# A change to a kernel

A Trainium2 kernel in raw Bass. Each change is traced through the code before it is run; then its result is given, and at the end why.

## The inputs

From the reference program:

~~~python
kernel_name = 'mk_prb_d2_jaxref_r8_1b3f9f'
~~~

The reference program's inputs, by name, type and shape:

~~~text
L0_attn_seq: float32 [4, 256, 256]
L0_attn_w_norm: float32 [256]
L0_attn_w_qkv: float32 [256, 6144]
L0_attn_w_out: float32 [2048, 256]
L0_attn_pm: float32 [2, 32, 16, 64]
L0_ffn_weight: float32 [256, 256]
L0_ffn_bias: float32 [256]
L0_ffn_ln_gamma: float32 [256]
L0_ffn_ln_beta: float32 [256]
L1_attn_w_qkv: float32 [2560, 256]
L1_attn_w_o: float32 [256, 2048]
L1_ffn_w_fc: float32 [1024, 256]
L1_ffn_w_proj: float32 [256, 1024]
~~~

## The kernel

This version passes the check below. Parts that the changes do not touch are left out, as marked.

~~~python
from contextlib import ExitStack
import numpy as np
import concourse.bass as bass
from concourse import mybir
F32 = mybir.dt.float32
F32R = mybir.dt.float32r
BF16 = mybir.dt.bfloat16
ALU = mybir.AluOpType
ACT = mybir.ActivationFunctionType
AX = mybir.AxisListType
P = 128
B, SEQ, DIM = 4, 256, 256
KC = DIM // P
H, DH = 32, 64
HKV = 4
HG = H // HKV
# ... lines 17 to 26 left out
ITS = B * HKV
UNITS = 6
C_ID, C_MASK, C_EVEN, C_ONE, C_QC, C_QS, C_KC, C_KS = (P * i for i in range(8))
C_ALL = 8 * P
def constants():
# ... lines 32 to 37 left out
    inv = (1.0 / np.float32(THETA) ** (np.arange(0, DH, 2, dtype=np.float32) / np.float32(DH))).astype(np.float32)
    for t in range(2):
# ... lines 40 to 43 left out
        at = DH * t
        c[:, C_QC + at:C_QC + at + DH] = cc * np.float32(DH ** -0.5)
        c[:, C_QS + at:C_QS + at + DH] = ss * np.float32(DH ** -0.5)
        c[:, C_KC + at:C_KC + at + DH] = cc
        c[:, C_KS + at:C_KS + at + DH] = ss
# ... lines 49 to 55 left out
assert len(ORDER) % RING == 0
UNIT = {key: n for n, key in enumerate(ORDER)}
RELEASES = {"yT0": "act", "ffn0T": "act", "wq0T": "act", "score0": "dve", "qkvT": "dve", "probT0": "act",
            "out0": "dve", "fcT": "act", "projT": "act", "yT1": "dve"}
HI = {u: sum(w in ("qkvT", "yT1") for w, _ in ORDER[:n + 1]) for u, n in UNIT.items()}
def released(engine, n):
    return sum(RELEASES[what] == engine for what, _ in ORDER[:n + 1])
def build(nc, seq, w_qkv0, w_out0, pm, w_ffn0, bias0, w_qkv1, w_o1, w_fc, w_proj, vec, const, out):
    with ExitStack() as ctx:
        def sb(name, shape, dt=F32):
            return ctx.enter_context(nc.sbuf_tensor(name, shape, dt))
        def sem(name):
            return ctx.enter_context(nc.semaphore(name))
        bank = [ctx.enter_context(nc.psum_tensor(f"bank{i}", [P, 512], F32)) for i in range(8)]
        cst = sb("cst", [P, C_ALL])
        ident = cst[:, C_ID:C_ID + P]
        ident_b = sb("ident_b", [P, P], BF16)
        mask_b = sb("mask_b", [P, 4, P], BF16)
        x = sb("x", [P, B, 2, DIM])
        stats = sb("stats", [P, 8, 6])
        mv = sb("mv", [P, 8, 2])
        tok = sb("tok", [P, 5, 8])
        fstat = sb("fstat", [P, 8, 12])
        fmv = sb("fmv", [P, 8, 2])
        ffac = sb("ffac", [P, 8, 8])
        vecs = sb("vecs", [P, 3, KC])
        neg_half = sb("neg_half", [P, 2, 8])
        wsum = sb("wsum", [P, 4])
        wscale = sb("wscale", [P, 4])
# ... lines 85 to 92 stand in the diff
            ends[0] = max(ends[0], offset + 4 * int(np.prod(shape[1:])))
            return nc.alloc_sbuf_tensor_at(name, shape, dt, offset=base + offset)
        K = 1024
        y0 = at("y0", 0, [P, B, 2, DIM])
        qkvT = [at(f"qkvT_{w}", 20 * K * i, [P, KC, QKV1], F32R) for i, w in enumerate(("hi", "lo"))]
        xT = [at(f"xT_{w}", 40 * K + 8 * K * i, [P, KC, B * SEQ], F32R) for i, w in enumerate(("hi", "lo"))]
        fcT = at("fcT", 56 * K, [P, KC, FF], F32R)
        projT = at("projT", 64 * K, [P, FF // P, DIM], F32R)
        woT = [at(f"woT_{w}", 72 * K + 16 * K * i, [P, HC, DIM], F32R) for i, w in enumerate(("hi", "lo"))]
# ... lines 102 to 104 left out
        xrT = at("xrT", 83 * K, [P, KC, B * P])
        wout0 = at("wout0", 88 * K, [P, HC, DIM])
        wq0 = at("wq0", 104 * K, [P, KC, H * DH])
        y1 = at("y1", 104 * K, [P, B, 2, DIM])
        ffn_h = [at(f"ffn_h{t}", k * K, [P, FF]) for t, k in enumerate((104, 112, 108, 116, 120, 124, 128, 132))]
# ... lines 110 to 116 stand in the diff
        xb = [at(f"xb_{w}", 136 * K + 2 * K * i, [P, 4, P], F32R) for i, w in enumerate(("hi", "lo"))]
# ... lines 118 to 125 stand in the diff
        rope_a = at("rope_a", 164 * K, [P, 2, 512])
# ... lines 127 to 132 stand in the diff
        wq0T = at("wq0T", 140 * K, [P, 4, 512])
        m0 = at("m0", 148 * K, [2 * H + 1, DIM])
# ... lines 135 to 141 stand in the diff
        filled = sem("filled")
        rel = {"act": sem("rel_act"), "dve": sem("rel_dve")}
        full_done, x_hi = sem("full_done"), sem("x_hi")
        hi_done = sem("hi_done")
        root_in, root_out = sem("root_in"), sem("root_out")
        const_done = sem("const_done")
        y0_done, y1_done = sem("y0_done"), sem("y1_done")
        sum_in, sum_out = sem("sum_in"), sem("sum_out")
        tern0, tern_fc, tern_proj = sem("tern0"), sem("tern_fc"), sem("tern_proj")
        lo0_done = sem("lo0_done")
        zeroed, pm_full, blk_done = sem("zeroed"), sem("pm_full"), sem("blk_done")
        gT_done, g_T = sem("gT_done"), sem("g_T")
        g_mm, g_done, m_full, m_done = sem("g_mm"), sem("g_done"), sem("m_full"), sem("m_done")
        e_in, e_out, prob0 = sem("e_in"), sem("e_out"), sem("prob0")
        f_fac, f_fc, f_gelu, f_norm, f_y, f_T, f_hi, f_lo, f_out, f_add = (
            sem("f_" + n) for n in ("fac", "fc", "gelu", "norm", "y", "T", "hi", "lo", "out", "add"))
        sh_full, sh_hi, sh_done = sem("sh_full"), sem("sh_hi"), sem("sh_done")
        xb_done = sem("xb_done")
# ... lines 160 to 178 stand in the diff
                iteration(it, 1, INNER)
                iteration(it + 1, 0, INNER)
            iteration(ITS - 1, 1, LAST)
        def unit_heads(u):
            return (4, 4 * u, P) if u < 2 else (2, 2 * (u - 2), 2 * P)
# ... lines 184 to 188 left out
        PROJECT_STEPS = {7: ("q0", "q1"), 8: ("kv",)}
        TURN_STEPS = {9: ("qT0", "qT1"), 10: ("qT2", "qT3"), 11: ("kT",)}
# ... lines 191 to 197 left out
        def _(sp):
# ... lines 199 to 203 left out
            piece = H * DH // WQ0_PIECES
# ... lines 205 to 217 left out
            for b, w in ((7, "wo0"), (6, "wo1")):
                sp.wait_ge(free[b], place(w, ITS, AFTER)[1] + 1)
# ... lines 220 to 222 left out
        def _(act):
            act.dma_start(vecs[:, :, :], vec).then_inc(ld["vec"], 16)
            act.dma_start(m0[2 * H:2 * H + 1, :], bias0.rearrange("(a n) -> a n", a=1)).then_inc(ld["bias"], 16)
# ... lines 226 to 229 left out
            act.wait_ge(zeroed, 3)
            act.wait_ge(pm_full, 1)
            ps = bank[6][:, 0:4 * H].rearrange("p (w j c s) -> p w s c j", w=2, j=2, s=2)
            for w, blk in enumerate((blk_k, blk_v)):
                own = blk[:, :].rearrange("p (c n) -> p c n", n=68)
                for s in range(2):
                    rows = slice(DH * s, DH * s + DH)
                    ins = nc.scalar.activation(own[rows, :, 2 * s:2 * s + 2], ps[rows, w, s, :, :], ACT.Copy)
            ins.then_inc(blk_done, 1)
            for j in range(HC // 2):
# ... lines 240 to 242 left out
                nc.scalar.activation(wq0T[:, j % 4, :], ps[:, :], ACT.Copy).then_inc(rel["act"], 1)
            act.wait_ge(ld["vec"], 16)
            for b in range(B):
                ps = unit("yT0", b)[:, :].rearrange("p (k t) -> p k t", k=KC)
                for k in range(KC):
                    ins = nc.scalar.activation(yT_full[:, b, 256 * k:256 * k + 256], ps[:, k, :], ACT.Identity,
                                               bias=vecs[:, 1, k:k + 1], scale=vecs[:, 0, k:k + 1])
# ... lines 250 to 256 left out
            nc.scalar.activation(ffn0T[:, :, :], ps[:, :].rearrange("p (k n) -> p k n", k=KC),
                                 ACT.Identity, bias=neg_magic[:, 0:1]).then_inc(rel["act"], 1)
            def fc_T(j):
                ps = unit("fcT", j)
                nc.scalar.activation(fcT[:, :, 256 * j:256 * j + 256], ps[:, :].rearrange("p (k n) -> p k n", k=KC),
                                     ACT.Identity, bias=neg_magic[:, 0:1]).then_inc(rel["act"], 1)
# ... lines 263 to 265 left out
            nc.scalar.activation(small[:, 1, :], small[:, 0, :], ACT.Exp).then_inc(e_out, 1)
            def qkv_hi(j):
                ps = unit("qkvT", j)
                nc.scalar.activation(qkvT[0][:, :, 256 * j:256 * j + 256], ps[:, :].rearrange("p (k n) -> p k n", k=KC),
                                     ACT.Copy).then_inc(hi_done, 1)
# ... lines 271 to 276 left out
            for what, j in ORDER[UNIT[("fcT", 2)]:UNIT[("yT1", 2)]]:
                if what == "fcT":
                    fc_T(j)
                elif what == "projT":
                    ps = unit("projT", j)
                    nc.scalar.activation(projT[:, 2 * j:2 * j + 2, :], ps[:, :].rearrange("p (k n) -> p k n", k=2),
                                         ACT.Identity, bias=neg_magic[:, 0:1]).then_inc(rel["act"], 1)
                elif what == "probT0":
                    ps = unit("probT0")
                    nc.scalar.activation(probT0[0:2 * H, :], ps[0:2 * H, :], ACT.Copy).then_inc(rel["act"], 1)
                elif what == "qkvT":
                    qkv_hi(j)
                elif what == "yT1":
                    y1_hi(j)
            def hi_lo_T(what, it, kind, par):
                b, n = place(what, it, kind)
                act.wait_ge(full[b], n + 1)
                if what == "kT":
                    dst = kT[par][:, :, :]
                    src = bank[b][:, :].rearrange("p (s t) -> p s t", s=2)
                else:
                    j = int(what[2])
                    c, h = j // 2, 4 * (j % 2)
                    dst = qT[par][:, h:h + 4, P * c:P * c + P]
                    src = bank[b][:, :].rearrange("p (h t) -> p h t", h=4)
                nc.scalar.activation(dst, src, ACT.Copy).then_inc(free[b], 1)
# ... lines 303 to 308 left out
            def hidden_hi(t, half):
                if 0 <= t < TILES:
                    act.wait_ge(f_T, 2 * t + half + 1)
                    nc.scalar.activation(hT[t % 2][0][:, 4 * half:4 * half + 4, :],
                                         bank[4][:, :].rearrange("p (k n) -> p k n", k=4),
                                         ACT.Copy).then_inc(f_hi, 1)
            def hidden_y(t):
                act.wait_ge(f_norm, t + 1)
                nc.scalar.activation(ffn_h[t][:, :], ffn_h[t][:, :], ACT.Identity, bias=ffac[:, t, 4:5],
                                     scale=ffac[:, t, 3:4]).then_inc(f_y, 1)
            act.wait_ge(f_fac, 1)
            for step in range(STEPS):
# ... lines 321 to 329 left out
                for n in SHADE_STEPS.get(step, ()):
                    act.wait_ge(sh_full, n + 1)
                    (hi, _), src = shade_places(n)
                    nc.scalar.activation(hi, src, ACT.Copy).then_inc(sh_hi, 1)
                for what in TURN_STEPS.get(step, ()):
                    hi_lo_T(what, -1, BEFORE, 0)
            def probs(it, u, par, kind):
                n = it * UNITS + u
                if u >= 3 or kind != FIRST:
                    act.wait_ge(t_full, n - 2)
                act.wait_ge(s_max, n + 1)
                heads, h, wide = unit_heads(u)
# ... lines 342 to 386 stand in the diff
            pool.memset(blk_v[:, :], 0.0).then_inc(zeroed, 1)
# ... lines 388 to 394 stand in the diff
                pool.tensor_tensor(a, a, neg_half[:, 0:a.shape[1], 0:a.shape[2]], ALU.pow).then_inc(root_out, 1)
            def own(ins, n):
                ins.then_inc(s_pool, 1)
                pool.wait_ge(s_pool, n)
            root(tok[:, 0:1, :], 1)
# ... lines 400 to 403 left out
            def sequence(it):
                for s in range(2):
                    ins = pool.tensor_copy(xb[s][:, :, :].rearrange("p (k c) t -> p k (c t)", k=KC),
                                           xT[s][:, :, bass.ds((it // HKV) * SEQ, SEQ)])
                ins.then_inc(xb_done, 1)
            def queries(it, kind, n):
                for c in range(2):
                    b, m = place(f"q{c}", it, kind)
                    pool.wait_ge(free[b], m + 1)
# ... lines 413 to 422 stand in the diff
                    own(pool.tensor_tensor(terms[0], *terms, ALU.add), n + c + 1)
                    pool.tensor_tensor(lo, terms[0], hi, ALU.subtract).then_inc(qn_done, 1)
            def keys(it, kind, n):
                b, m = place("kv", it, kind)
                pool.wait_ge(free[b], m + 1)
                k1, k2 = rope_k[:, 0, :, :], rope_k[:, 1, :, :]
                for w in range(2):
                    pool.tensor_tensor(k_nat[:, 0, :, w, :].bitcast(F32R), k1, k2, ALU.add)
                own(pool.tensor_tensor(k1, k1, k2, ALU.add), n + 3)
# ... lines 432 to 439 stand in the diff
            for step in range(TILES + 1):
                if step >= 1:
                    root(ffac[:, step - 1:step, 1:2], step + B + 2)
                if step == 4:
                    pool.wait_ge(sh_done, SHADE_QKV)
                    pool.wait_ge(rel["dve"], released("dve", UNIT[("yT1", 0)]))
                    sequence(0)
            prepare(-1, BEFORE, 0, True)
            prepare(0, FIRST, OWN, True)
# ... lines 449 to 454 stand in the diff
            def link(ins):
                count[0] += 1
                ins.then_inc(s_dve, 1)
                dve.wait_ge(s_dve, count[0])
            def ask(dst, src, eps):
                dve.tensor_scalar(dst, src, eps, None, ALU.add).then_inc(root_in, 1)
# ... lines 461 to 481 left out
            dve.tensor_scalar(rc, var, 1.0 + EPS_LN, EPS_LN * EPS_LN, ALU.mult, ALU.add).then_inc(root_in, 1)
            link(dve.tensor_scalar(ms, var, EPS_LN, None, ALU.add))
            link(dve.reciprocal(ms, ms))
            link(dve.tensor_tensor(ms, ms, var, ALU.mult))
            link(dve.tensor_scalar(c, ms, EPS_LN, None, ALU.add))
            link(dve.reciprocal(c, c))
            link(dve.tensor_scalar(ms, ms, EPS_RMS, None, ALU.add))
            dve.tensor_tensor(f1, ms, c, ALU.mult).then_inc(root_in, 1)
            for n, (name, w) in enumerate((("ffn0", nat_ffn0), ("fc", nat_fc))):
# ... lines 491 to 493 left out
            for t in range(8):
                ins = dve.tensor_scalar(y0[:, t // 2, t % 2, :], x[:, t // 2, t % 2, :], mean[:, t:t + 1], rc[:, t:t + 1],
                                        ALU.subtract, ALU.mult)
                if t % 2:
                    ins.then_inc(y0_done, 1)
            def ternary(w, inverse):
                link(dve.tensor_scalar(w, w, inverse, 1.0, ALU.mult, ALU.min))
# ... lines 501 to 506 left out
            dve.tensor_scalar(winv[:, 0:1], bank[7][:, 0:1], 1.0 / (DIM * DIM), 1e-5, ALU.mult, ALU.add)
            link(dve.tensor_scalar(wscale[:, 1:3], bank[7][:, 1:3], 1.0 / (DIM * FF), None, ALU.mult))
            link(dve.tensor_scalar(winv[:, 1:3], wscale[:, 1:3], EPS_BIT, None, ALU.add))
            link(dve.reciprocal(winv[:, 0:3], winv[:, 0:3]))
# ... lines 511 to 513 left out
            for b in range(B):
# ... lines 515 to 519 left out
                dve.tensor_tensor(xT[1][:, :, at], whole, xT[0][:, :, at].bitcast(F32), ALU.subtract).then_inc(lo0_done, 1)
# ... lines 521 to 543 left out
            def qkv_lo(j):
# ... lines 545 to 547 left out
                dve.tensor_tensor(qkvT[1][:, :, at], ps[:, :].rearrange("p (k n) -> p k n", k=KC),
                                  qkvT[0][:, :, at].bitcast(F32), ALU.subtract).then_inc(rel["dve"], 1)
# ... lines 550 to 563 left out
            for what, b in ORDER[UNIT[("out0", 0)]:UNIT[("yT1", 2)]]:
# ... lines 565 to 568 left out
                else:
# ... lines 570 to 574 left out
                    own = slice(2 * b, 2 * b + 2)
                    link(dve.tensor_scalar(r[:, own], var[:, own], EPS_LN, None, ALU.add))
                    link(dve.reciprocal(ms[:, own], r[:, own]))
                    link(dve.tensor_tensor(ms[:, own], ms[:, own], var[:, own], ALU.mult))
# ... lines 579 to 583 left out
            link(dve.reciprocal(f1, ms))
            link(dve.tensor_tensor(f1, f1, ms, ALU.mult))
            link(dve.tensor_tensor(c, c, f1, ALU.mult))
            dve.tensor_scalar(ffac[:, :, 0], c, wscale[:, 1:2], None, ALU.mult).then_inc(f_fac, 1)
            def hidden_stats(t):
# ... lines 589 to 594 left out
                link(dve.reciprocal(ffac[:, t, 2:3], fv))
                link(dve.tensor_tensor(ffac[:, t, 2:3], ffac[:, t, 2:3], fv, ALU.mult))
            def hidden_factors(t):
                dve.wait_ge(root_out, t + B + 3)
                link(dve.tensor_scalar(ffac[:, t, 3:4], ffac[:, t, 1:2], ffac[:, t, 2:3], wscale[:, 2:3], ALU.mult, ALU.mult))
                dve.tensor_scalar(ffac[:, t, 4:5], ffac[:, t, 3:4], fmv[:, t, 0:1], -1.0, ALU.mult, ALU.mult).then_inc(f_norm, 1)
            def hidden_lo(t, half):
                dve.wait_ge(f_hi, 2 * t + half + 1)
                dve.tensor_tensor(hT[t % 2][1][:, 4 * half:4 * half + 4, :], bank[4][:, :].rearrange("p (k n) -> p k n", k=4),
                                  hT[t % 2][0][:, 4 * half:4 * half + 4, :].bitcast(F32), ALU.subtract).then_inc(f_lo, 1)
# ... lines 605 to 608 left out
            def rope_q(c, it, kind):
                b, n = place(f"q{c}", it, kind)
                dve.wait_ge(full[b], n + 1)
                if kind != BEFORE:
                    dve.wait_ge(qn_done, it * 2 + c + 1)
                q = bank[b][:, :].rearrange("p (h s d) -> p h s d", h=HG, s=2)
                cos = cst[:, C_QC + DH * c:C_QC + DH * c + DH].rearrange("p (a n) -> p a n", a=1).to_broadcast([P, HG, DH])
                sin = cst[:, C_QS + DH * c:C_QS + DH * c + DH].rearrange("p (a s d) -> p a s d", a=1, s=2)
                dve.tensor_tensor(rope_a[:, c, :].rearrange("p (h d) -> p h d", h=HG),
                                  bank[b][:, :].rearrange("p (h d) -> p h d", h=HG), cos, ALU.mult)
                b4 = rope_b[:, c, :].rearrange("p (h s d) -> p h s d", h=HG, s=2)
                for s in range(2):
                    ins = dve.tensor_tensor(b4[:, :, s, :], q[:, :, 1 - s, :],
                                            sin[:, :, s, :].to_broadcast([P, HG, DH // 2]), ALU.mult)
                ins.then_inc(free[b], 1)
            def rope_kv(it, kind, par):
                b, n = place("kv", it, kind)
                dve.wait_ge(full[b], n + 1)
                if kind != BEFORE:
                    dve.wait_ge(kn_done, it + 1)
# ... lines 629 to 640 stand in the diff
                    y1_lo(2)
                    y1_lo(3)
                if 0 <= t < TILES:
                    hidden_lo(t, 0)
# ... lines 645 to 652 left out
                for n in SHADE_STEPS.get(step, ()):
                    dve.wait_ge(sh_hi, n + 1)
                    (hi, lo), src = shade_places(n)
                    dve.tensor_tensor(lo, src, hi.bitcast(F32), ALU.subtract).then_inc(sh_done, 1)
                if step == min(PROJECT_STEPS):
                    dve.wait_ge(ld["rope"], 16)
                for what in PROJECT_STEPS.get(step, ()):
                    if what == "kv":
                        rope_kv(-1, BEFORE, 0)
                    else:
                        rope_q(int(what[1]), -1, BEFORE)
            def maxima(it, u, par):
                dve.wait_ge(s_full, it * UNITS + u + 1)
                heads, h, _ = unit_heads(u)
# ... lines 667 to 718 stand in the diff
        def _(pe):
            def ring(what, j=0):
                n = UNIT[(what, j)]
                if n >= RING:
# ... lines 723 to 725 left out
            def transposes(ps, blocks):
                for j, a in enumerate(blocks):
                    ins = pe.transpose(ps[:, P * j:P * j + P], a, ident)
                return ins
# ... lines 730 to 732 left out
            for w in range(2):
                for j in range(2):
                    col = (2 * w + j) * H
                    ins = pe.transpose(bank[6][:, col:col + H], pmn[:, w, j, :, :].rearrange("p a d -> p (a d)"), cst[0:H, C_ID:C_ID + H])
# ... lines 737 to 797 left out
            pe.wait_ge(ld["bias"], 16)
            def out_0(b):
# ... lines 800 to 802 left out
                for e in range(2):
# ... lines 804 to 806 left out
                    for k in range(KC):
                        for s in range(2):
                            col = SEQ * b + P * e
# ... lines 810 to 824 left out
            def fc(t):
                if t >= 2:
                    pe.wait_ge(f_gelu, t - 1)
                col = SEQ * (t // 2) + t % 2
# ... lines 829 to 862 left out
            W = [(0, 0), (1, 0), (0, 1)]
            def group_cols(w, k, it, what):
# ... lines 865 to 867 left out
                kv = w[:, k, H * DH:QKV1].rearrange("p (w n) -> p w n", w=2)
                return kv[:, :, bass.ds(g * DH, DH)]
            def project_q(c, it, kind):
                b, n = place(f"q{c}", it, kind)
                if n > 0 or kind == INNER:
                    pe.wait_ge(free[b], n)
# ... lines 874 to 876 left out
                for s, w in W:
# ... lines 878 to 880 left out
                ins.then_inc(full[b], 1)
            def project_kv(it, kind):
                b, n = place("kv", it, kind)
                pe.wait_ge(free[b], n)
                for c in range(2):
                    i = 0
                    for s, w in W:
                        for k in range(KC):
                            ins = pe.matmul(bank[b][:, P * c:P * c + P].rearrange("p (w d) -> p w d", w=2), xb[s][:, 2 * k + c, :],
                                            group_cols(qkvT[w], k, it, "kv"), start=i == 0, stop=i == 5)
                            i += 1
                ins.then_inc(full[b], 1)
            def turn(what, it, kind):
                b, n = place(what, it, kind)
                pe.wait_ge(free[b], n)
                if what == "kT":
                    pe.wait_ge(kn_done, it + 2)
                    blocks = [k_nat[:, s, c, :, :].rearrange("p w d -> p (w d)") for s in range(2) for c in range(2)]
                else:
                    j = int(what[2])
                    c, h = j // 2, 4 * (j % 2)
                    pe.wait_ge(qn_done, it * 2 + 2 + c + 1)
                    blocks = [q_nat[:, c, h + i, :, :].rearrange("p s d -> p (s d)") for i in range(4)]
                transposes(bank[b], blocks).then_inc(full[b], 1)
            pe.wait_ge(rel["act"], released("act", len(ORDER) - 1))
            pe.wait_ge(rel["dve"], released("dve", UNIT[("yT1", 1)]))
            for step in range(STEPS):
# ... lines 908 to 921 left out
                for n in SHADE_STEPS.get(step, ()):
                    shade_T(n)
                for what in PROJECT_STEPS.get(step, ()):
                    if what == "kv":
                        project_kv(-1, BEFORE)
                    else:
                        pe.wait_ge(sh_done, len(SHADE))
                        project_q(int(what[1]), -1, BEFORE)
                for what in TURN_STEPS.get(step, ()):
                    turn(what, -1, BEFORE)
# ... lines 932 to 938 stand in the diff
                    pe.wait_ge(f_gelu, TILES)
                ps = bank[u % 2]
                heads, h, keys = unit_heads(u)
                c = 1 if u >= 2 else 0
                for j in range(heads):
                    for s in range(2):
                        pe.matmul(ps[:, keys * j:keys * j + keys], qT[par][:, h + j, P * c:P * c + P], kT[par][:, s, 0:keys],
                                  start=j == 0 and s == 0, stop=False, skip_group_check=True)
                diag = ps[:, :].rearrange("p (h k) -> p h k", h=heads)[:, :, P * c:P * c + P]
                pe.matmul(diag, ident_b[:, :], mask_b[:, 0:heads, :], start=False, stop=True,
                          skip_group_check=True).then_inc(s_full, 1)
            def prob_T(it, u, early=False):
# ... lines 951 to 986 stand in the diff
                    for j in range(4):
                        rhs = woT[w][:, bass.ds(g * 4 + j, 1), :].rearrange("p a n -> p (a n)")
                        ins = pe.matmul(bank[b][:, 0:DIM], oT[s][:, j, e:e + 2 * P - 1:2], rhs, start=i == 0, stop=i == 11)
                        i += 1
                ins.then_inc(full[b], 1)
            def iteration(it, par, kind):
                for u in range(UNITS):
                    scores(it, u, par, kind)
                    if u == 0 and kind != LAST:
                        project_q(0, it, kind)
                    if u >= 2:
                        prob_T(it, u - 2, early=kind == FIRST and u < 4)
                    elif kind != FIRST:
                        prob_T(it - 1, u + 4)
                    if u >= 3:
# ... lines 1002 to 1033 stand in the diff
            heads_out(ITS - 1, 3, 1)
# ... lines 1035 to 1042 stand in the diff
        "L1_attn_w_qkv", "L1_attn_w_o", "L1_ffn_w_fc", "L1_ffn_w_proj"]
_VECS = ["L0_ffn_ln_gamma", "L0_ffn_ln_beta", "L0_attn_w_norm"]
def kernel(**inputs):
    import concourse.bacc as bacc
    from concourse.bass_utils import run_bass_kernel_spmd
# ... lines 1048 to 1057 left out
    args.append(nc.dram_tensor("out_0_dram", (B, SEQ, DIM), F32, kind="ExternalOutput").ap())
# ... lines 1059 to 1061 left out
~~~

## The check

Each version is built for the chip and then run in the instruction-level simulator with its race detector on. The run must end, and the outputs must be finite and agree with the reference within bounds. A version can fail by a data race, a semaphore race, a deadlock, NaN or inf, wrong values, a read of memory that it has not written, or a refusal by the build. The simulator fills memory that was never written with NaN and refuses most reads of bytes that still belong to an earlier tile. The race detector takes semaphore waits and drains, with what follows from them, as order. Queue order serves between TensorE's matmuls and transposes, except in the row-tile case below; on another engine it does not order a compute instruction's write after an earlier compute instruction's read, whatever the distance. It also counts as data races, when nothing orders them, two engines on one PSUM bank and 32-partition quadrant, reads included; two matmuls from different row tiles of one tiling mode into one bank and quadrant; and two Pool instructions in which different Q7 cores both read or both write the same 16 partitions, the cores being counted from each operand's start partition. A wait on an engine's compute instruction covers its earlier compute instructions. Most reads of SBUF or PSUM bytes last written under another tensor's name are refused, padding included.

## Change 1, to the kernel above

~~~diff
--- before.py
+++ after.py
@@ -85,8 +85,6 @@
         winv = sb("winv", [P, 4])
         neg_magic = sb("neg_magic", [P, 1])
         neg_max = [sb(f"neg_max{i}", [P, 16]) for i in range(2)]
-        sums = [sb(f"sums{i}", [P, 16]) for i in range(2)]
-        rsum = [sb(f"rsum{i}", [P, 16]) for i in range(2)]
         base = (nc.sbuf_base + 63) // 64 * 64
         ends = [0]
         def at(name, offset, shape, dt=F32):
@@ -110,7 +108,6 @@
         kT = [at(f"kT{i}", 104 * K + 2 * K * i, [P, 2, SEQ], F32R) for i in range(2)]
         k_nat = at("k_nat", 108 * K, [P, 2, 2, 2, DH])
         rope_k = at("rope_k", 110 * K, [P, 2, 2, DH])
-        v = [at(f"v{i}", 111 * K + K // 2 * i, [P, 2, DH]) for i in range(2)]
         oT = [at(f"oT_{w}", 112 * K + 4 * K * i, [P, 4, SEQ], F32R) for i, w in enumerate(("hi", "lo"))]
         nat_qkv = at("nat_qkv", 120 * K, [P, QKV1 // P, DIM])
         qT = [at(f"qT{i}", 120 * K + 8 * K * i, [P, HG, SEQ], F32R) for i in range(2)]
@@ -118,8 +115,9 @@
         hT = [[at(f"hT{i}_{w}", 140 * K + 8 * K * i + 4 * K * j, [P, FF // P, P], F32R) for j, w in enumerate(("hi", "lo"))]
               for i in range(2)]
         prob = [at(f"prob{i}", 140 * K + 2 * K * i, [P, 512]) for i in range(3)]
-        probT = [at(f"probT{i}", 146 * K + 2 * K * i, [P, 512]) for i in range(3)]
-        o_n = at("o_n", 152 * K, [P, 2, 512])
+        probT = [[at(f"probT{i}_{w}", (146 + 2 * i + 4 * j) * K, [P, 512], F32R) for j, w in enumerate(("hi", "lo"))]
+                 for i in range(2)]
+        rec = at("rec", 154 * K, [P, 512])
         yT_full = at("yT_full", 156 * K, [P, B, 512])
         q_nat = at("q_nat", 156 * K, [P, 2, HG, 2, DH])
         nat_proj = at("nat_proj", 164 * K, [P, 2, FF])
@@ -127,6 +125,8 @@
         rope_b = at("rope_b", 168 * K, [P, 2, 512])
         nat_fc = at("nat_fc", 180 * K, [P, FF // P, DIM])
         nat_o = at("nat_o", 172 * K, [P, 2, H * DH])
+        o_full = at("o_full", 172 * K, [P, 4, SEQ])
+        v = [at(f"v{i}", (188 + 2 * i) * K, [P, 2, 2, P], F32R) for i in range(2)]
         nat_ffn0 = at("nat_ffn0", 172 * K, [P, 2, DIM])
         ffn0T = at("ffn0T", 174 * K, [P, KC, DIM], F32R)
         pmn = at("pmn", 176 * K, [H, 2, 2, 2, DH])
@@ -135,7 +135,7 @@
         gT = at("gT", 149 * K, [2 * H, DIM])
         g0 = at("g0", 150 * K, [P, KC, 2 * H])
         blk_k = at("blk_k", 151 * K, [P, HC * 68])
-        assert base + ends[0] <= nc.sbuf_usable_end
+        assert base + ends[0] <= nc.sbuf_usable_end, (base, ends[0], nc.sbuf_usable_end)
         ld = {n: sem("ld_" + n) for n in ("x", "cst", "vec", "bias", "pm", "ffn0", "wout", "qkv", "o", "fc", "proj", "rope")}
         ld_wq0 = [sem(f"ld_wq0_{i}") for i in range(WQ0_PIECES)]
         s_dve, s_pool = sem("s_dve"), sem("s_pool")
@@ -160,19 +160,22 @@
         full = {6: sem("full6"), 7: sem("full7")}
         free = {6: sem("free6"), 7: sem("free7")}
         qn_done, kn_done = sem("qn_done"), sem("kn_done")
-        s_full, s_max, s_exp, t_full, t_done, pv_done = (sem(n) for n in
-                                                         ("s_full", "s_max", "s_exp", "t_full", "t_done", "pv_done"))
-        rs_done, normed, oT_hi = sem("rs_done"), sem("normed"), sem("oT_hi")
+        s_full, s_max, s_exp, t_full, t_hi, t_lo, pv_done = (sem(n) for n in
+                                                             ("s_full", "s_max", "s_exp", "t_full", "t_hi", "t_lo", "pv_done"))
+        ones_done, v_hi = sem("ones_done"), sem("v_hi")
+        rec_done, o_done, oT_hi, oT_lo = sem("rec_done"), sem("o_done"), sem("oT_hi"), sem("oT_lo")
         stored = sem("stored")
         block = ctx.enter_context(nc.Block())
-        FILLS = {7: ["q0", "oT0", "qT0", "qT2", "qT3", "wo0"], 6: ["q1", "kv", "qT1", "oT1", "kT", "wo1"]}
+        FILLS = {7: ["q0", "kv", "qT0", "qT2", "wo0"], 6: ["q1", "qT1", "qT3", "kT", "wo1"]}
         BEFORE, FIRST, INNER, LAST, AFTER = range(5)
+        def fills(it):
+            return it * 5 + 3
         def place(what, it, kind):
             b = 7 if what in FILLS[7] else 6
-            there = [w for w in FILLS[b] if (w[0:2] in ("oT", "wo") and kind in (INNER, LAST, AFTER))
+            there = [w for w in FILLS[b] if (w[0:2] == "wo" and kind in (INNER, LAST, AFTER))
                      or (w[0] in "qk" and kind in (BEFORE, FIRST, INNER))]
-            before = {BEFORE: 0, FIRST: 4, LAST: (ITS - 1) * 6 + 2, AFTER: (ITS - 1) * 6 + 4}
-            return b, (before[kind] if kind in before else it * 6 + 2) + there.index(what)
+            before = {BEFORE: 0, FIRST: 4, LAST: fills(ITS - 1), AFTER: fills(ITS - 1) + 1}
+            return b, (before[kind] if kind in before else fills(it)) + there.index(what)
         def iterations(engine, iteration):
             iteration(0, 0, FIRST)
             with engine.Fori(1, ITS - 1, 2) as it:
@@ -342,45 +345,42 @@
                 h += 8 * (u >= 2)
                 for j in range(heads):
                     ins = nc.scalar.activation(prob[u % 3][:, wide * j:wide * j + wide], bank[u % 2][:, wide * j:wide * j + wide],
-                                               ACT.Exp, bias=neg_max[par][:, h + j:h + j + 1],
-                                               accum_out=sums[par][:, h + j:h + j + 1])
+                                               ACT.Exp, bias=neg_max[par][:, h + j:h + j + 1])
                 ins.then_inc(s_exp, 1)
             def probs_T(it, u, early=False):
                 n = it * UNITS + u
                 act.wait_ge(t_full, n + 1)
                 if not early:
-                    act.wait_ge(pv_done, n - 2)
-                nc.scalar.activation(probT[u % 3][:, :], bank[2 + u % 2][:, :], ACT.Copy).then_inc(t_done, 1)
-            def heads_T(c, it, kind):
-                b, n = place(f"oT{c}", it, kind)
-                act.wait_ge(full[b], n + 1)
-                nc.scalar.activation(oT[0][:, :, P * c:P * c + P], bank[b][:, :].rearrange("p (c t) -> p c t", c=4),
-                                     ACT.Copy).then_inc(oT_hi, 1)
+                    act.wait_ge(pv_done, n - 1)
+                nc.scalar.activation(probT[u % 2][0][:, :], bank[2 + u % 2][:, :], ACT.Copy).then_inc(t_hi, 1)
+            def heads_hi(c, it, kind):
+                act.wait_ge(o_done, (it - 1) * UNITS + (2 if c == 0 else 6))
+                if c == 0 and kind in (INNER, LAST):
+                    for b in (6, 7):
+                        act.wait_ge(full[b], fills(it))
+                elif c == 0:
+                    for b in (6, 7):
+                        act.wait_ge(full[b], fills(ITS - 1) + 1)
+                nc.scalar.activation(oT[0][:, :, P * c:P * c + P], o_full[:, :, P * c:P * c + P], ACT.Copy).then_inc(oT_hi, 1)
             def iteration(it, par, kind):
                 for u in range(UNITS):
                     if u >= 2:
-                        probs_T(it, u - 2, early=kind == FIRST and u < 5)
+                        probs_T(it, u - 2, early=kind == FIRST and u < 4)
                     elif kind != FIRST:
                         probs_T(it - 1, u + 4)
                     probs(it, u, par, kind)
-                    if u == 1 and kind != FIRST:
-                        heads_T(0, it, kind)
-                    if kind != LAST and u == 3:
-                        hi_lo_T("qT0", it, kind, 1 - par)
-                        hi_lo_T("qT1", it, kind, 1 - par)
-                    if kind != LAST and u == 4:
-                        hi_lo_T("qT2", it, kind, 1 - par)
-                    if u == 4 and kind != FIRST:
-                        heads_T(1, it, kind)
-                    if kind != LAST and u == 4:
-                        hi_lo_T("qT3", it, kind, 1 - par)
-                    if kind != LAST and u == 5:
-                        hi_lo_T("kT", it, kind, 1 - par)
+                    if u == 0 and kind != FIRST:
+                        heads_hi(0, it, kind)
+                    if u == 3 and kind != FIRST:
+                        heads_hi(1, it, kind)
+                    if kind != LAST:
+                        for what in {3: ("qT0", "qT1"), 4: ("qT2", "qT3"), 5: ("kT",)}.get(u, ()):
+                            hi_lo_T(what, it, kind, 1 - par)
             iterations(act, iteration)
             for u in (4, 5):
                 probs_T(ITS - 1, u)
             for c in range(2):
-                heads_T(c, ITS, AFTER)
+                heads_hi(c, ITS, AFTER)
         @block.gpsimd
         def _(pool):
             pool.memset(blk_k[:, :], 0.0).then_inc(zeroed, 1)
@@ -388,7 +388,10 @@
             pool.wait_ge(zeroed, 2)
             pool.memset(probT0[2 * H:2 * H + 1, :], 1.0).then_inc(zeroed, 1)
             pool.wait_ge(zeroed, 3)
-            pool.memset(neg_half[:, :], -0.5).then_inc(zeroed, 1)
+            for i in range(2):
+                pool.memset(v[i][:, :, 0, DH:P].bitcast(F32), 1.0).then_inc(ones_done, 1)
+                pool.memset(v[i][:, :, 1, DH:P].bitcast(F32), 0.0).then_inc(ones_done, 1)
+            pool.memset(neg_half[:, :, :], -0.5).then_inc(zeroed, 1)
             pool.wait_ge(zeroed, 4)
             def root(a, n):
                 pool.wait_ge(root_in, n)
@@ -413,10 +416,10 @@
                     if c == 0 and kind != BEFORE:
                         if kind == FIRST:
                             pool.wait_ge(full[6], place("kT", -1, BEFORE)[1] + 1)
-                            pool.wait_ge(full[7], place("qT3", -1, BEFORE)[1] + 1)
+                            pool.wait_ge(full[7], place("qT2", -1, BEFORE)[1] + 1)
                         else:
-                            pool.wait_ge(full[6], it * 6 + 2)
-                            pool.wait_ge(full[7], it * 6 + 2)
+                            pool.wait_ge(full[6], fills(it))
+                            pool.wait_ge(full[7], fills(it))
                     hi, lo = (q_nat[:, c, :, s, :] for s in range(2))
                     terms = [a.rearrange("p (h d) -> p h d", h=HG) for a in (rope_a[:, c, :], rope_b[:, c, :])]
                     pool.tensor_tensor(hi.bitcast(F32R), *terms, ALU.add)
@@ -432,8 +435,17 @@
                 for w in range(2):
                     ins = pool.tensor_tensor(k_nat[:, 1, :, w, :], k1, k_nat[:, 0, :, w, :], ALU.subtract)
                 ins.then_inc(kn_done, 1)
+            def heads_lo(c, it):
+                pool.wait_ge(oT_hi, it * 2 - 1 + c)
+                at = slice(P * c, P * c + P)
+                pool.tensor_tensor(oT[1][:, :, at], o_full[:, :, at], oT[0][:, :, at].bitcast(F32), ALU.subtract).then_inc(oT_lo, 1)
             def prepare(it, kind, n, more):
+                heads = kind not in (BEFORE, FIRST)
+                if heads:
+                    heads_lo(0, it)
                 queries(it, kind, n)
+                if heads:
+                    heads_lo(1, it)
                 keys(it, kind, n)
                 if more:
                     sequence(it + 2)
@@ -449,6 +461,9 @@
             with pool.Fori(1, ITS - 2) as it:
                 prepare(it, INNER, OWN * (it + 1), True)
             prepare(ITS - 2, INNER, OWN * (ITS - 1), False)
+            for it in (ITS - 1, ITS):
+                for c in range(2):
+                    heads_lo(c, it)
         @block.vector
         def _(dve):
             count = [0]
@@ -629,12 +644,17 @@
                 kv = bank[b][:, 0:2 * P].rearrange("p (c w d) -> p c w d", c=2, w=2)
                 cos = cst[:, C_KC:C_KC + P].rearrange("p (c d) -> p c d", c=2)
                 sin = cst[:, C_KS:C_KS + P].rearrange("p (c s d) -> p c s d", c=2, s=2)
+                if kind == BEFORE:
+                    dve.wait_ge(ones_done, 4)
+                dve.tensor_copy(v[par][:, :, 0, 0:DH], kv[:, :, 1, :]).then_inc(v_hi, 1)
                 dve.tensor_tensor(rope_k[:, 0, :, :], kv[:, :, 0, :], cos, ALU.mult)
                 for s in range(2):
                     d = DH // 2
                     dve.tensor_tensor(rope_k[:, 1, :, d * s:d * s + d], kv[:, :, 0, d * (1 - s):d * (1 - s) + d],
                                       sin[:, :, s, :], ALU.mult)
-                dve.tensor_copy(v[par][:, :, :], kv[:, :, 1, :]).then_inc(free[b], 1)
+                dve.wait_ge(v_hi, it + 2)
+                dve.tensor_tensor(v[par][:, :, 1, 0:DH], kv[:, :, 1, :], v[par][:, :, 0, 0:DH].bitcast(F32),
+                                  ALU.subtract).then_inc(free[b], 1)
             for step in range(STEPS):
                 t = step - 3
                 if step == 1:
@@ -667,52 +687,53 @@
                 h += 8 * (u >= 2)
                 dve.tensor_reduce(neg_max[par][:, h:h + heads], bank[u % 2][:, :].rearrange("p (h k) -> p h k", h=heads),
                                   AX.X, ALU.max, negate=True).then_inc(s_max, 1)
-            def normalise(it, c, par):
-                dve.wait_ge(pv_done, it * UNITS + (2 if c == 0 else 6))
-                dve.reciprocal(rsum[par][:, 8 * c:8 * c + 8], sums[par][:, 8 * c:8 * c + 8]).then_inc(rs_done, 1)
-                dve.wait_ge(rs_done, it * 2 + c + 1)
-                dve.tensor_tensor(o_n[:, c, :].rearrange("p (h d) -> p h d", h=HG),
-                                  bank[4 + c][:, :].rearrange("p (h d) -> p h d", h=HG),
-                                  rsum[par][:, 8 * c:8 * c + 8].rearrange("p (h a) -> p h a", a=1).to_broadcast([P, HG, DH]),
-                                  ALU.mult).then_inc(normed, 1)
-            def heads_lo(c, it, kind):
-                b, n = place(f"oT{c}", it, kind)
-                dve.wait_ge(oT_hi, it * 2 - 1 + c)
-                dst = slice(P * c, P * c + P)
-                dve.tensor_tensor(oT[1][:, :, dst], bank[b][:, :].rearrange("p (c t) -> p c t", c=4),
-                                  oT[0][:, :, dst].bitcast(F32), ALU.subtract).then_inc(free[b], 1)
+            def probs_lo(it, u):
+                dve.wait_ge(t_hi, it * UNITS + u + 1)
+                hi, lo = probT[u % 2]
+                dve.tensor_tensor(lo[:, :], bank[2 + u % 2][:, :], hi[:, :].bitcast(F32), ALU.subtract).then_inc(t_lo, 1)
+            def normalise(it, u, first=False):
+                n = it * UNITS + u
+                dve.wait_ge(pv_done, n + 1)
+                heads, h, _ = unit_heads(u)
+                c, ps = (1 if u >= 2 else 0), bank[4 + u % 2]
+                if u or not first:
+                    dve.wait_ge(o_done, n)
+                dve.reciprocal(rec[0:DH, 0:P * heads], ps[DH:P, 0:P * heads]).then_inc(rec_done, 1)
+                dve.wait_ge(rec_done, n + 1)
+                if u in (0, 2) and not first:
+                    dve.wait_ge(oT_lo, it * 2 - (1 if u == 0 else 0))
+                for odd in range(2):
+                    o, f = (a.rearrange("p (j s q) -> p j s q", s=2, q=P)[:, :, odd, :] for a in (ps[0:DH, 0:P * heads], rec[0:DH, 0:P * heads]))
+                    ins = dve.tensor_tensor(o_full[DH * odd:DH * odd + DH, h // 2:(h + heads) // 2, P * c:P * c + P], o, f, ALU.mult)
+                ins.then_inc(o_done, 1)
             def add_out(e, it, kind):
                 b, n = place(f"wo{e}", it, kind)
                 dve.wait_ge(full[b], n + 1)
                 dst = x[:, bass.ds((it - 1) // HKV, 1), e, :]
                 dve.tensor_tensor(dst, dst, bank[b][:, 0:DIM].rearrange("p (a n) -> p a n", a=1), ALU.add).then_inc(free[b], 1)
             def iteration(it, par, kind):
-                maxima(it, 0, par)
-                if kind != LAST:
-                    rope_q(0, it, kind)
-                maxima(it, 1, par)
-                if kind != FIRST:
-                    heads_lo(0, it, kind)
-                if kind != LAST:
-                    rope_q(1, it, kind)
-                maxima(it, 2, par)
-                if kind != FIRST:
-                    normalise(it - 1, 1, 1 - par)
-                if kind != LAST:
-                    rope_kv(it, kind, 1 - par)
-                maxima(it, 3, par)
-                maxima(it, 4, par)
-                normalise(it, 0, par)
-                if kind != FIRST:
-                    heads_lo(1, it, kind)
-                maxima(it, 5, par)
+                for u in range(UNITS):
+                    maxima(it, u, par)
+                    if u >= 2:
+                        probs_lo(it, u - 2)
+                    elif kind != FIRST:
+                        probs_lo(it - 1, u + 4)
+                    if u in (0, 1) and kind != LAST:
+                        rope_q(u, it, kind)
+                    if u >= 3:
+                        normalise(it, u - 3, first=kind == FIRST)
+                    elif kind != FIRST:
+                        normalise(it - 1, u + 3)
+                    if u == 2 and kind != LAST:
+                        rope_kv(it, kind, 1 - par)
                 if kind != FIRST:
                     add_out(0, it, kind)
                     add_out(1, it, kind)
             iterations(dve, iteration)
-            normalise(ITS - 1, 1, 1)
-            heads_lo(0, ITS, AFTER)
-            heads_lo(1, ITS, AFTER)
+            for u in (4, 5):
+                probs_lo(ITS - 1, u)
+                normalise(ITS - 1, u - 1)
+            normalise(ITS - 1, 5)
             for e in range(2):
                 add_out(e, ITS, AFTER)
         @block.tensor
@@ -932,7 +953,7 @@
             def scores(it, u, par, kind):
                 if u == 0:
                     for b in (6, 7):
-                        pe.wait_ge(free[b], 4 if kind == FIRST else it * 6 + 1)
+                        pe.wait_ge(free[b], 4 if kind == FIRST else fills(it) - 1)
                 if u >= 2 or kind != FIRST:
                     pe.wait_ge(s_exp, it * UNITS + u - 1)
                 elif u == 0:
@@ -951,36 +972,31 @@
                 n = it * UNITS + u
                 pe.wait_ge(s_exp, n + 1)
                 if not early:
-                    pe.wait_ge(t_done, n - 1)
+                    pe.wait_ge(t_lo, n - 1)
                 transposes(bank[2 + u % 2], [prob[u % 3][:, P * j:P * j + P] for j in range(4)]).then_inc(t_full, 1)
             def heads_out(it, u, par, first=False):
                 n = it * UNITS + u
-                pe.wait_ge(t_done, n + 1)
-                if first:
+                pe.wait_ge(t_lo, n + 1)
+                if not first:
+                    pe.wait_ge(o_done, n - 1)
+                elif u == 0:
                     pe.wait_ge(f_add, TILES)
-                elif u in (0, 2):
-                    pe.wait_ge(normed, it * 2 - (1 if u == 0 else 0))
-                heads, h, _ = unit_heads(u)
-                for j in range(heads):
-                    col = DH * (h + j)
-                    if u < 2:
-                        ins = pe.matmul(bank[4][:, col:col + DH], probT[u % 3][:, P * j:P * j + P], v[par][:, 0, :], start=True, stop=True)
-                    else:
-                        for k in range(2):
-                            ins = pe.matmul(bank[5][:, col:col + DH], probT[u % 3][:, P * (2 * j + k):P * (2 * j + k) + P], v[par][:, k, :],
-                                            start=k == 0, stop=k == 1)
+                elif u == 2:
+                    pe.wait_ge(o_done, 1)
+                chunks = 1 if u < 2 else 2
+                ps = bank[4 + u % 2][:, 0:512 // chunks]
+                i = 0
+                for k in range(chunks):
+                    for w, s in W:
+                        p = probT[u % 2][s][:, :].rearrange("p (h k q) -> p h k q", k=chunks, q=P)[:, :, k, :]
+                        ins = pe.matmul(ps.rearrange("p (h q) -> p h q", q=P), v[par][:, k, w, :], p,
+                                        start=i == 0, stop=i == 3 * chunks - 1)
+                        i += 1
                 ins.then_inc(pv_done, 1)
-            def turn_heads(c, it, kind):
-                b, n = place(f"oT{c}", it, kind)
-                pe.wait_ge(free[b], n)
-                pe.wait_ge(normed, it * 2 - 1 + c)
-                transposes(bank[b], [o_n[:, c, P * j:P * j + P] for j in range(4)]).then_inc(full[b], 1)
             def project_out(e, it, kind):
                 b, n = place(f"wo{e}", it, kind)
                 pe.wait_ge(free[b], n)
-                for c in range(2):
-                    ob, on = place(f"oT{c}", it, kind)
-                    pe.wait_ge(free[ob], on + 1)
+                pe.wait_ge(oT_lo, it * 2)
                 g = (it - 1) % HKV
                 i = 0
                 for s, w in W:
@@ -1002,32 +1018,19 @@
                         heads_out(it, u - 3, par, first=kind == FIRST)
                     elif kind != FIRST:
                         heads_out(it - 1, u + 3, 1 - par)
-                    if u == 1:
-                        if kind != FIRST:
-                            turn_heads(0, it, kind)
-                        if kind != LAST:
+                    if kind != LAST:
+                        if u == 1:
                             project_q(1, it, kind)
-                    if u == 2 and kind != LAST:
-                        project_kv(it, kind)
-                    if u == 3 and kind != LAST:
-                        turn("qT0", it, kind)
-                        turn("qT1", it, kind)
-                    if u == 4:
-                        if kind != LAST:
-                            turn("qT2", it, kind)
-                        if kind != FIRST:
-                            turn_heads(1, it, kind)
-                        if kind != LAST:
-                            turn("qT3", it, kind)
-                    if u == 5:
-                        if kind != LAST:
-                            turn("kT", it, kind)
-                        if kind != FIRST:
-                            project_out(0, it, kind)
-                            project_out(1, it, kind)
+                        if u == 2:
+                            project_kv(it, kind)
+                        for what in {3: ("qT0", "qT1"), 4: ("qT2", "qT3"), 5: ("kT",)}.get(u, ()):
+                            turn(what, it, kind)
+                    if u == 5 and kind != FIRST:
+                        project_out(0, it, kind)
+                        project_out(1, it, kind)
                 if kind == FIRST:
                     pe.wait_ge(free[6], place("kT", it, kind)[1] + 1)
-                    pe.wait_ge(free[7], place("qT3", it, kind)[1] + 1)
+                    pe.wait_ge(free[7], place("qT2", it, kind)[1] + 1)
             pe.wait_ge(const_done, 1)
             iterations(pe, iteration)
             prob_T(ITS - 1, 4)
@@ -1035,8 +1038,6 @@
             prob_T(ITS - 1, 5)
             heads_out(ITS - 1, 4, 1)
             heads_out(ITS - 1, 5, 1)
-            for c in range(2):
-                turn_heads(c, ITS, AFTER)
             for e in range(2):
                 project_out(e, ITS, AFTER)
 _INS = ["L0_attn_seq", "L0_attn_w_qkv", "L0_attn_w_out", "L0_attn_pm", "L0_ffn_weight", "L0_ffn_bias",
~~~

### Trace

1. The hunks in order.
- `sums`/`rsum` go. `v` moves to 188K as [P,2,2,P] F32R, `probT` becomes 2 hi/lo pairs at 146–154K, `rec` sits at 154K, `o_full` at 172K, and `o_n` goes.
- `t_hi`, `t_lo`, `ones_done`, `v_hi`, `rec_done`, `o_done` and `oT_lo` are added; `FILLS`, `fills` and `place` are renumbered without oT.
- ACT: no `accum_out`; `probs_T` writes hi; `heads_hi` reads `o_full`.
- Pool: ones/zeros memsets into `v`, full waits by `fills(it)`, and `heads_lo` moves here.
- DVE: hi/lo `v`, `probs_lo`, a per-unit `normalise` and a new order.
- PE: `scores` waits, three-term `heads_out` into banks 4/5, no `turn_heads`.

2. Space. The printed named tensors give 4096+256+1024+8192+192+64+160+384+64+256 = 14688. With 32-byte slots, `vecs` is 32, `neg_half` 64, the four small ones 128 and `neg_max` 128, so 15040. The highest printed end is 192K = 196608, total 211648. The Trainium skill's SBUF page gives about 208 KiB usable, which leaves about 1,200 bytes. The starting `sbuf_base` is not printed; nothing shown exceeds the limit.

3. Overlaps. `nat_fc` is 180–188K and `nat_o` 172–188K, so the `v` slots (188–190K, 190–192K) meet no printed tensor. `o_full` (172–176K) lies on `nat_o`. Its writer waits `pv_done`, incremented by PE after its last shade transpose. `rec` lies on `hT1_lo`, whose PE reads precede `pv_done` too. `probT` is written after `t_full`, also later on PE than the hidden-layer matmuls.

4. Fill numbers. BEFORE: bank 7 has q0=0, kv=1, qT0=2, qT2=3; bank 6 has q1, qT1, qT3, kT. FIRST is 4..7. For it=1, `fills`=8, with wo at 12; it=2 starts at 13; it=14 is 73..77. LAST wo is 78 and AFTER 79, and the final wait is 80. Does `fills(it) - 1` in `scores` miss a turn? At it=2 it is 12, which covers fill 11 (qT2 or kT). At it=1 it is 7, one short, but FIRST ends with explicit waits of 8 on both banks. At it=15, 77 covers fill 76, qT2/kT of it=14. `free` takes increments from DVE and ACT, but each fill waits for the preceding free, so they cannot cross.

5. `v` writers. The memsets cover columns 64:128 of both halves; `rope_kv` covers 0:64. Before the first write DVE waits `ones_done` 4. Within DVE, `v_hi` reaches 1 for it=-1 and the wait is `it + 2` = 1. PE waits `t_lo`, a later DVE instruction, so it sees both. Reuse: at u=2 DVE runs `normalise(it - 1, 5)`, which waits `pv_done` it*6, before overwriting `v[1 - par]`. PE has then finished that slot.

6. Arithmetic of `heads_out`. `for w, s in W` gives v_hi·p_hi, v_lo·p_hi, v_hi·p_lo. Rows 64:128 are ones in w=0 and zeros in w=1, so they hold sum(p_hi)+sum(p_lo), the denominator. For u<2 the moving view is [P,4,128] into 512 columns; for u>=2 it is [P,2,128] at chunk k into 256, matching prob blocks 2*head+k. One start and one stop per bank group hold. `normalise` puts even heads in partitions 0:64 and odd in 64:128, pair index `h // 2`, as the old 128-column transposes did.

7. Are the operands legal? `reciprocal` reads PSUM partitions 64:128 and writes SBUF 0:64. Start partitions are multiples of 32 and there is a single input. The `tensor_tensor` has one PSUM and one SBUF input, both from partition 0, which the PSUM page's one-PSUM-input rule permits. Pool's `heads_lo` uses SBUF only, every operand from partition 0. The ones/zeros are written through a `bitcast(F32)` view of an F32R tensor; the values are exact in the narrower format. The Trainium skill does not say whether a builder insists on an F32R-typed writer, and no printed line does.

8. Banks 2/3. `prob_T(n)` waits `t_lo` n-1, so unit n-2 has been read by ACT (hi) and then DVE (lo). DVE waits `t_hi` before touching that bank, so the two readers do not meet. `probT[u % 2]` is rewritten after `pv_done` n-1, that is, after unit n-2; units 0 and 1 are early. Six units keep parity across iterations.

9. Banks 4/5. `heads_out(n)` waits `o_done` n-1, the normalisation of n-2. In FIRST, u=0 waits `f_add`, u=1 follows on PE, and u=2 waits 1. `rec` is rewritten after `o_done` n and read after `rec_done` n+1. No hole there.

10. `o_full` and `oT`. `heads_hi(0, it)` waits `o_done` (it-1)*6+2, and c=1 waits +6. `normalise(it, 0)` waits `oT_lo` 2it-1, which is `heads_lo(0, it)`; u=2 waits 2it. Pool waited `oT_hi`, so ACT's read is covered as well. Rewriting `oT` must follow `project_out(it - 1)`: ACT waits `full` at `fills(it)`, at AFTER 79, and Pool inherits it. `project_out` waits `oT_lo` 2it, covering both halves.

11. Can these waits form a ring? For a middle trip, Pool runs `heads_lo(0)` (ACT u=0), queries (DVE u=0,1), `heads_lo(1)` (ACT u=3, needing DVE u=2), then keys. PE's qT turns at u=3 need only queries; kT and wo at u=5 need the rest. DVE's u=5 wait for 2it needs Pool's second half, which depends on nothing from DVE u=5. Last trip: Pool's tail issues `heads_lo` for 15 and 16, so `oT_lo` reaches 32. LAST needs 29 and 30, AFTER needs 32. PE, ACT and DVE tails pair unit by unit.

12. At PE u, `heads_out` for u-3 needs `probs_lo` from DVE step u-1 and normalisation of u-5 from DVE step u-2. ACT `probs_T` for u-2 needs `heads_out` for u-4 from PE step u-1. All point backward, so the pipeline advances.

13. Weighing: no step produced a fault. The riskiest access is the reuse of `o_full`/`oT` across DVE, ACT, Pool and PE, closed by `dve.wait_ge(oT_lo, it * 2 - (1 if u == 0 else 0))` and the `fills(it)` waits. Residual risk is a build refusal, from about 1,200 bytes of margin or the F32-view memset. The forecast is a pass.

Verdict before the run: it passes the check (chance of passing: 77 in 100).

### Result

The version passed the check.

## Why change 1 passed

A near version failed with a data race:

~~~text
RaceCondition: Single-core race (core 0)
WRITE(rec_95) without proper synchronization with prior op READ(rec_95) which is DVE instruction #265, but this WRITE is only synchronized with DVE instructions through #264.
Prior Instruction I-1310 : DVE TensorTensor wait:S[rec_done]>=1 out=[dt.float32@o_full_103_set:[[1024, 64], [256, 2], [1, 128]]] in=[dt.float32@bank4_set:[[512, 64], [256, 2], [1, 128]], dt.float32@rec_95_set:[[512, 64], [256, 2], [1, 128]]] op=AluOpType.mult 
Current Instruction I-1317 : DVE Reciprocal wait:S[pv_done]>=2 out=[dt.float32@rec_95_set:[[512, 64], [1, 512]]] in=[dt.float32@bank5_set+32768:[[512, 64], [1, 512]]]  update:S[rec_done]++1
~~~

From that version to this one:

~~~diff
--- before.py
+++ after.py
@@ -697,4 +697,6 @@
                 heads, h, _ = unit_heads(u)
                 c, ps = (1 if u >= 2 else 0), bank[4 + u % 2]
+                if u or not first:
+                    dve.wait_ge(o_done, n)
                 dve.reciprocal(rec[0:DH, 0:P * heads], ps[DH:P, 0:P * heads]).then_inc(rec_done, 1)
                 dve.wait_ge(rec_done, n + 1)
~~~

The version holds because every reuse of the single buffer `rec` waits for the multiply that last read it. `normalise` writes `rec` with `dve.reciprocal(rec[0:DH, 0:P * heads], ...)` and then reads it in two `tensor_tensor` instructions, the second of which increments `o_done`. The next unit's reciprocal overwrites the same bytes. By the check's stated rule, queue order on DVE does not order a write after an earlier read, so a wait is needed.

This version has it: `if u or not first:` `dve.wait_ge(o_done, n)`. Unit n is the (n+1)th normalisation, so `o_done` at n means that all earlier ones have finished. Only unit 0 of the first iteration skips it, and nothing has read `rec` before that.

The near version lacks these two lines. Its message shows Reciprocal I-1317, with `wait:S[pv_done]>=2` (unit 1), writing `rec_95` after TensorTensor I-1310 (unit 0, `rec_done>=1`) read it. DVE was synchronised only through #264, while the read is #265. The `pv_done` wait at that point covers PE's work on bank 5 and does not establish completion of DVE's read of `rec`.

On a chip. No chip run of this version is shown, and a pass in the simulator leaves that open.

The trace in hindsight. The forecast was right. Step 9 decided it: "`rec` is rewritten after `o_done` n and read after `rec_done` n+1", the very wait whose removal fails. It gave that line a single clause, and step 13 named the `o_full`/`oT` reuse as riskiest instead.

Step 5's count of `v_hi` holds: for it=-1 the wait is -1 + 2 = 1. The other counts hold too: 14688, 15040 and 211648 bytes, with a margin of about 1,200; `fills(1)` = 8, `fills(15)` = 78, final waits 80; `oT_lo` 32.

The pass settles the space margin and the F32-view memset for the build. Step 2 rested on an unprinted `sbuf_base`.

To carry over. When one scratch buffer is rewritten on the same DVE queue in each unit, find the wait on the completion of its last reader; a wait for the new input from PE need not cover it.
